# A change to a kernel

A Trainium2 kernel in Tile. Each change is traced through the code before it is run; then its result is given, and at the end why.

## The inputs

From the reference program:

~~~python
kernel_name = 'mk_adj_resnorm_d4_adj_128_c7d676'
~~~

The reference program's inputs, by name, type and shape:

~~~text
x: float32 [2708, 128]
adj: float32 [2708, 2708]
L0_gnn_W: float32 [128, 128]
L0_gnn_a: float32 [256, 1]
L1_gnn_W: float32 [128, 128]
L1_gnn_b: float32 [128]
L2_gnn_W: float32 [128, 128]
L2_gnn_a: float32 [64]
L3_gnn_msg_w: float32 [128, 256]
L3_gnn_msg_b: float32 [128]
L3_gnn_upd_w: float32 [128, 256]
L3_gnn_upd_b: float32 [128]
L3_gnn_ln_w: float32 [128]
L3_gnn_ln_b: float32 [128]
~~~

## The kernel

This version passes the check below. Parts that the changes do not touch are left out, as marked.

~~~python
from contextlib import ExitStack
import concourse.bass as bass
import concourse.tile as tile
from concourse import mybir
from concourse._compat import with_exitstack
from concourse.masks import make_identity
F32 = mybir.dt.float32
BF16 = mybir.dt.bfloat16
I32 = mybir.dt.int32
U32 = mybir.dt.uint32
AF = mybir.ActivationFunctionType
ALU = mybir.AluOpType
AX = mybir.AxisListType
PSUM = bass.MemoryType.PSUM
DRAM = bass.MemoryType.DRAM
P = 128
BANK = 512
LN_EPS = 1e-5
# ... lines 19 to 22 left out
HEADS = 4
SLOTS = 24
# ... lines 25 to 62 left out
):
    nc = tc.nc
    N, D = x.shape
    NB = -(-N // P)
    NF = N // P
    NP = NB * P
    NC = -(-N // BANK)
    HD = D // HEADS
    HSCALE = float(HD) ** -0.5
    RESIDENT = 4
    HALVES = (range(0, 3), range(3, NC))
    def rows(b):
        return min(P, N - b * P)
    def blk(b):
        return slice(b * P, (b + 1) * P)
    const = ctx.enter_context(tc.tile_pool(name="s_const", bufs=1))
    small = ctx.enter_context(tc.tile_pool(name="s_small", bufs=3))
    dram = ctx.enter_context(tc.tile_pool(name="s_dram", bufs=1, space=DRAM))
    W_ = 2 * D + 2 * HEADS + 2
    XD = const.tile([P, NB, W_], F32, name="XD")
    X = XD[:, :, :D]
    XP = XD[:, :, D : W_ - 2]
    H = XP[:, :, :D]
    DD = XD[:, :, W_ - 2 :]
    nc.gpsimd.memset(X[:, NF:, :], 0.0)
    for k in (slice(0, NF // 2), slice(NF // 2, NF)):
# ... lines 89 to 91 left out
    nc.sync.dma_start(X[: rows(NF), NF, :], x[NF * P :, :])
    TAB = const.tile([P, sum(w for _, w in TABLE)], F32, name="TAB")
    nc.scalar.dma_start(TAB, consts)
    part, at = {}, 0
# ... lines 96 to 98 left out
    ident = part["ident"]
    def load_row(q, t, src):
        q.dma_start(t, src.partition_broadcast(P))
    W0 = const.tile([P, D], F32, name="W0")
    nc.scalar.dma_start(W0, w0)
    A1 = const.tile([P, D], F32, name="A1")
    load_row(nc.scalar, A1, a0[:D, :].rearrange("d o -> (d o)"))
    DG = const.tile([P, NB], F32, name="DG")
    nc.scalar.dma_start(DG, diag)
# ... lines 108 to 114 stand in the diff
    nc.gpsimd.memset(AJI, 0.0)
    for h in range(HEADS):
        k = slice(h * HD, (h + 1) * HD)
        nc.gpsimd.dma_start(AJI[k, h : h + 1], a2[:HD, :])
        nc.gpsimd.dma_start(AJI[k, HEADS + h : HEADS + h + 1], a2[HD:, :])
    WD = const.tile([P, D], F32, name="WD")
    nc.gpsimd.dma_start(WD, msgT[D:, :])
    W3 = const.tile([P, 3 * D], F32, name="W3")
    nc.gpsimd.dma_start(W3[:, :D], msgT[:D, :])
# ... lines 124 to 128 left out
    for i, src in enumerate((msg_b, msg_b, upd_b)):
        nc.gpsimd.dma_start(BIAS[:1, i * D : (i + 1) * D], src.partition_broadcast(1))
    LN_W = const.tile([P, D], F32, name="LN_W")
    load_row(nc.gpsimd, LN_W, ln_w)
    LN_B = const.tile([P, D], F32, name="LN_B")
    load_row(nc.gpsimd, LN_B, ln_b)
    LT = const.tile([P, P], F32, name="LT")
    nc.gpsimd.tensor_copy(LT, part["lt"])
    ONES = const.tile([P, P], F32, name="ONES")
    nc.vector.memset(ONES, 1.0)
    LANE = const.tile([P, P], BF16, name="LANE")
    nc.gpsimd.tensor_copy(LANE, part["lane"])
    SUM = const.tile([P, NB], F32, name="SUM")
    HALF = const.tile([P, NB], F32, name="HALF")
    nc.gpsimd.memset(HALF, -0.5)
    FL = const.tile([P, 8], F32, name="FL")
    nc.gpsimd.memset(FL, 0.0)
    V = const.tile([P, NB, SLOTS], F32, name="V")
    nc.gpsimd.memset(V, 0.0)
    LIDX = const.tile([P, NB, SLOTS], U32, name="LIDX")
# ... lines 149 to 156 stand in the diff
        t = small.tile(shape, F32, name=f"rs_t{tag}")
        keep(nc.vector.tensor_scalar(
            y.bitcast(I32), v.bitcast(I32), -0.5, float(0x5F3759DF), ALU.mult, ALU.add
        ))
        for step in range(3):
            keep(nc.vector.scalar_tensor_tensor(t, y, -0.5, y, ALU.mult, ALU.mult))
# ... lines 163 to 190 stand in the diff
        t = ps.tile([P, BANK], F32, name=name)
        for i, b in enumerate(blocks):
            nc.tensor.transpose(t[:, blk(i)], b, ident)
        xt = small.tile([P, BANK], F32, name="xt")
        nc.scalar.copy(xt[:, : len(blocks) * P], t[:, : len(blocks) * P])
        return xt
    HAVE = const.tile([P, NB], F32, name="HAVE")
    CNT = const.tile([P, NB], F32, name="CNT")
    stage = ExitStack()
    lists = stage.enter_context(tc.tile_pool(name="s_lists", bufs=1))
    held = stage.enter_context(tc.tile_pool(name="s_held", bufs=1))
    S = lists.tile([P, NP], F32, name="S")
    nc.gpsimd.memset(S[:, N:], 0.0)
    ACC = lists.tile([P, NB, 4], F32, name="ACC")
    UW = lists.tile([P, NB, 4], BF16, name="UW")
    nc.vector.memset(UW[:, :, 3:4], 1.0)
    F4 = lists.tile([P, NB, 4], BF16, name="F4")
    nc.vector.memset(F4[:, :, 3:4], 1.0)
    f = lists.tile([P, NB], F32, name="f")
    resident = {}
    def parts(dst, src, pool, n):
        rest = pool.tile([P, n], F32, name=f"rest{n}")
        nc.vector.tensor_copy(dst[:, :, 0], src)
        nc.vector.tensor_tensor(rest, src, dst[:, :, 0], ALU.subtract)
        nc.vector.tensor_copy(dst[:, :, 1], rest)
        nc.vector.tensor_tensor(rest, rest, dst[:, :, 1], ALU.subtract)
        nc.vector.tensor_copy(dst[:, :, 2], rest)
    with (
        tc.tile_pool(name="s1", bufs=1) as one,
        tc.tile_pool(name="s1h", bufs=4) as stream,
        tc.tile_pool(name="s1b", bufs=2) as sb,
        tc.tile_pool(name="s1_ps", bufs=2, space=PSUM) as ps,
        tc.tile_pool(name="s1_w", bufs=1, space=PSUM) as pw,
    ):
# ... lines 225 to 229 left out
        for bs in groups(4):
            n = len(bs)
            g = slice(bs[0], bs[-1] + 1)
            xt = transposed([X[:, b, :] for b in bs], ps)
# ... lines 234 to 237 left out
            for i, b in enumerate(bs):
                junk = sb.tile([P, D], F32, name="junk")
# ... lines 240 to 243 left out
            for jb in bs:
# ... lines 245 to 249 left out
                    sign = stream.tile([P, N], BF16, name="hi")
# ... lines 251 to 253 left out
                    a = stream.tile([P, N], BF16, name="hi")
# ... lines 255 to 257 left out
                for ib in range(NB):
                    nc.tensor.matmul(
                        ws[:, ib, :], m[:r, blk(ib)], UW[:r, jb, :],
                        start=jb == 0 and ib == 0, stop=jb == NB - 1,
                        skip_group_check=True,
                    )
        t = ps.tile([P, BANK], F32, name="tr_ps")
# ... lines 265 to 275 left out
        ends = one.tile([P, 2], F32, name="ends")
# ... lines 277 to 279 left out
        t = ps.tile([P, BANK], F32, name="tr_ps")
        nc.tensor.transpose(t[:2, :P], ends, ident)
        top = one.tile([2, 1], F32, name="top")
# ... lines 283 to 289 left out
        nc.scalar.activation(f, e, AF.Exp, bias=neg[:, 0:1])
# ... lines 291 to 296 left out
    def order(ps, nat):
        K = 32
        room = [nat.tile([P, N - 1], F32, name="nat") for _ in range(2)]
        at = [0, 0]
# ... lines 301 to 314 left out
        shape = [P, NB, K]
        oh = table_of(space(0, NB * K, BF16), K)
        compare(oh, shape, deg, part["kk"])
        before = table_of(space(0, (NB + 1) * K, BF16), K)
# ... lines 319 to 330 left out
        t = ps.tile([P, BANK], F32, name="q_ps")[:, :K]
# ... lines 332 to 335 left out
        place = table_of(space(0, NB * K, F32), K)
# ... lines 337 to 345 left out
        hi = space(0, NB, F32).bitcast(I32)
        nc.vector.tensor_scalar(hi, ri, 7, None, ALU.logical_shift_right)
        nc.vector.tensor_scalar(ri, ri, P - 1, None, ALU.bitwise_and)
        hif = space(0, NB, F32)
        nc.vector.tensor_copy(hif, hi)
# ... lines 351 to 355 left out
        shape = [P, NB, NB]
        on = table_of(space(1, NB * NB, BF16), NB)
        compare(on, shape, hif, part["kk"][:, :NB])
        B = space(1, 2 * NB * NB, BF16).rearrange("p (b a k) -> p b a k", a=2, k=NB)
        nc.vector.tensor_tensor(
            B[:, :, 0, :], on, part["kk"][:, :NB].unsqueeze(2).to_broadcast(shape), ALU.mult
        )
        nc.vector.tensor_scalar(B[:, :, 1, :], on, part["part"], None, ALU.mult)
        t = ps.tile([P, BANK], F32, name="q_ps")[:, : 2 * NB]
# ... lines 365 to 367 left out
                start=b == 0, stop=b == NB - 1,
            )
        nc.vector.tensor_scalar(PERMF, t[:, :NB], float(P), None, ALU.mult)
        nc.vector.tensor_tensor(PERMF, PERMF, t[:, NB:], ALU.add)
        nc.vector.tensor_copy(PERM, PERMF)
        self1 = space(0, NB, F32)
        nc.vector.tensor_scalar(self1, DG, 0.0, None, ALU.is_gt)
        nc.vector.tensor_tensor(DD[:, :, 1], ACC[:, :, 3], self1, ALU.subtract)
# ... lines 376 to 389 stand in the diff
        def load(b):
            if b < NB:
                t = tiles[b] = nat.tile([P, N - 1], F32, name="nat")
# ... lines 393 to 409 stand in the diff
            t = tiles.pop(b)
            rounds = -(-CAPS[b] // 8)
            pieces = (1, 8, 16)[rounds - 1]
            if pieces == 1:
                pinned(nc.vector.max(V[:, b, 0:8], t))
                yield 1.0
            else:
                c = junk.tile([P, 16 * 8], F32, name="cand")[:, : 8 * pieces]
                for k in range(pieces):
                    at = slice((N - 1) * k // pieces, (N - 1) * (k + 1) // pieces)
                    pinned(nc.vector.max(c[:, 8 * k : 8 * k + 8], t[:, at]))
                for k in range(rounds):
                    o = V[:, b, 8 * k : 8 * k + 8]
                    pinned(nc.vector.max(o, c))
                    if k < rounds - 1:
                        pinned(nc.vector.match_replace(c, o, c, -1.0))
                yield 1.0 + 0.1 * rounds
            for k in range(rounds):
                s = slice(8 * k, 8 * k + 8)
# ... lines 429 to 436 stand in the diff
    TS = dram.tile([NP, W_], F32, name="TS")
    H2 = lists.tile([P, NB, D], F32, name="H2")
    with (
        tc.tile_pool(name="l_at", bufs=4) as stream,
        tc.tile_pool(name="l_nat", bufs=3) as nat,
        tc.tile_pool(name="l_junk", bufs=1) as junk,
        tc.tile_pool(name="l_s", bufs=2) as sb,
        tc.tile_pool(name="l_acc", bufs=3, space=PSUM) as pa,
        tc.tile_pool(name="l_z", bufs=1, space=PSUM) as pz,
        tc.tile_pool(name="l_t", bufs=2, space=PSUM) as pt,
    ):
        short = junk.tile([P, BANK], F32, name="short")
        nc.gpsimd.memset(short, 0.0)
        signs = [junk.tile([P, 3 * BANK], BF16, name=f"sign{i}") for i in range(2)]
        passes = entries(nat, junk)
        due = [0.0]
        def search(n):
            due[0] += n
            while due[0] > 0.0:
                done = next(passes, None)
                if done is None:
# ... lines 458 to 508 stand in the diff
            streamed = [jb for jb in range(NB) if jb not in resident]
            turn = streamed + sorted(resident) if h else sorted(resident) + streamed
            def product(n, jb, a, i):
# ... lines 512 to 529 stand in the diff
                else:
                    a = stream.tile([P, 3 * BANK], F32, name="ah")[:, : hi - lo]
                    nc.sync.dma_start(a[:r], adjT[jb * P : jb * P + r, lo:hi])
                if n < NB - (RESIDENT if h else 1):
                    for i in range(len(half)):
                        product(n, jb, a, i)
# ... lines 536 to 634 stand in the diff
    X3 = late.tile([P, NB, D], F32, name="X3")
    with (
        tc.tile_pool(name="l2", bufs=1) as one,
# ... lines 638 to 645 stand in the diff
                pinned(G_.indirect_dma_start(
                    ga[:, i, :], None, TA, bass.IndirectOffsetOnAxis(ap=LIDX[:, b, 0:1], axis=0)
                ))
        for k, bs in enumerate(sets):
            nc.sync.dma_start(
                OWN[:, bs[0] : bs[-1] + 1, :],
                TS[bs[0] * P : (bs[-1] + 1) * P, :].rearrange("(b p) c -> p b c", p=P),
            )
        XO = OWN[:, :, :D]
# ... lines 655 to 742 stand in the diff
        tc.tile_pool(name="l3", bufs=1) as one,
        tc.tile_pool(name="l3_g", bufs=4) as gp,
        tc.tile_pool(name="l3_w", bufs=2) as wp,
        tc.tile_pool(name="l3_o", bufs=3) as op,
        tc.tile_pool(name="l3_s", bufs=3) as sb,
        tc.tile_pool(name="l3_ps", bufs=2, space=PSUM) as ps,
    ):
        X3B = one.tile([P, NB, D], F32, name="X3B")
        pinned(V_.tensor_tensor(W3[:, D : 2 * D], W3[:, :D], WD, ALU.add))
        pinned(V_.tensor_tensor(X3B, X3, LN_B.unsqueeze(1).to_broadcast([P, NB, D]), ALU.add))
        def conditions():
            has = one.tile([P, NB, SLOTS], F32, name="has")
            pinned(V_.tensor_scalar(has, V, 0.0, None, ALU.is_gt))
            count = one.tile([P, NB], F32, name="count")
            for b in range(NB):
                pinned(V_.tensor_reduce(count[:, b : b + 1], has[:, b, : CAPS[b]], AX.X, ALU.add))
            pinned(V_.tensor_tensor(count, count, OWN[:, :, W_ - 1], ALU.not_equal))
            pinned(V_.tensor_reduce(FL[:, 4:5], count, AX.X, ALU.max))
            odd = one.tile([P, NB], F32, name="odd")
            pinned(V_.tensor_tensor(odd, CNT, HAVE, ALU.not_equal))
            pinned(V_.tensor_reduce(FL[:, 2:3], odd, AX.X, ALU.max))
            same = one.tile([P, NB, SLOTS - 1], F32, name="same")
            pinned(V_.tensor_tensor(same, V[:, :, 1:], V[:, :, : SLOTS - 1], ALU.is_equal))
            pinned(V_.tensor_tensor(same, same, V[:, :, 1:], ALU.mult))
            pinned(V_.tensor_reduce(FL[:, 3:4], same, AX.XY, ALU.max))
            gap = one.tile([P, NB], F32, name="gap")
            pinned(V_.tensor_tensor(gap, V[:, :, 0], OWN[:, :, W_ - 2], ALU.max))
            pinned(V_.tensor_tensor(gap, gap, V[:, :, 1], ALU.subtract))
            pinned(V_.tensor_scalar(gap, gap, 4e-7, None, ALU.is_lt))
            pinned(V_.scalar_tensor_tensor(gap, PERMF, float(N), gap, ALU.is_lt, ALU.mult))
# ... lines 773 to 785 left out
        place = {k: (i, k - lo) for i, (lo, hi) in enumerate(SETS) for k in range(lo, hi)}
        ys, sums, mids, Gs, Ms, Ws, ready = {}, {}, {}, {}, {}, {}, []
# ... lines 788 to 822 left out
        def update(k):
# ... lines 824 to 832 left out
            if not j:
                ys[i] = op.tile([P, 4, D], F32, name="yo")
                sums[i] = op.tile([P, 4, 2], F32, name="mv")
# ... lines 836 to 845 left out
        def norms(i):
            lo, hi = SETS[i]
# ... lines 848 to 873 left out
        def stores(k):
            while ready and ready[0][0] <= k:
                _, b, h = ready.pop(0)
# ... lines 877 to 923 left out
):
    nc = tc.nc
    N, D = x.shape
    NB = -(-N // P)
    NF = N // P
    NC = -(-N // BANK)
    HD = D // HEADS
    HSCALE = float(HD) ** -0.5
    def rows(b):
        return min(P, N - b * P)
    def cols(c):
        return slice(c * BANK, min(N, (c + 1) * BANK))
    const = ctx.enter_context(tc.tile_pool(name="const", bufs=1))
    small = ctx.enter_context(tc.tile_pool(name="small", bufs=4))
    dram = ctx.enter_context(tc.tile_pool(name="scratch", bufs=1, space=DRAM))
    ident = const.tile([P, P], F32, name="ident")
    make_identity(nc, ident)
    X = const.tile([P, NB, D], F32, name="X")
    XT = const.tile([P, N], F32, name="XT")
    H = const.tile([P, NB, D], F32, name="H")
# ... lines 944 to 947 left out
    def load_row(src, name):
        t = const.tile([P, D], F32, name=name)
        nc.sync.dma_start(t, src.partition_broadcast(P))
        return t
# ... lines 952 to 958 left out
    W1 = load_weight(w1T, "W1")
    W2 = load_weight(w2, "W2")
# ... lines 961 to 964 left out
    B1 = load_row(b1, "B1")
# ... lines 966 to 987 left out
    def normalise(Y):
        v = small.tile([P, NB], F32, name="ln_v")
        nc.vector.tensor_scalar(v, MV[:, :, 1], LN_EPS, None, ALU.add)
        rstd = small.tile([P, NB], F32, name="ln_r")
        inverse_sqrt(rstd, v, [P, NB])
        for b in range(NB):
            r = rows(b)
            nc.vector.tensor_scalar(
                Y[:r, b, :], Y[:r, b, :], MV[:r, b, 0:1], rstd[:r, b : b + 1],
                ALU.subtract, ALU.mult,
            )
# ... lines 999 to 1001 left out
            t = ps.tile([P, BANK], F32, name="tr_ps")
# ... lines 1003 to 1007 left out
    def project(b, w, ps, name="pj_ps"):
# ... lines 1009 to 1037 left out
    with (
        tc.tile_pool(name="l0a", bufs=1) as sb,
        tc.tile_pool(name="l0a_ps", bufs=2, space=PSUM) as ps,
# ... lines 1041 to 1052 left out
    with (
        tc.tile_pool(name="l0b", bufs=3) as sb,
        tc.tile_pool(name="l0b_ps", bufs=1, space=PSUM) as ps,
    ):
        acc = ps.tile([2, NC * BANK], F32, name="e_ps")
        for b in range(NB):
            r = rows(b)
            at = sb.tile([P, N], F32, name="at")
# ... lines 1061 to 1077 left out
    with (
        tc.tile_pool(name="l0c_e", bufs=1) as eb,
        tc.tile_pool(name="l0c", bufs=2) as sb,
        tc.tile_pool(name="l0c_t", bufs=3, space=PSUM) as ps,
        tc.tile_pool(name="l0c_o", bufs=2, space=PSUM) as pso,
    ):
# ... lines 1084 to 1087 left out
        for b in range(NB):
# ... lines 1089 to 1098 left out
            top = small.tile([P, 1], F32, name="top")
# ... lines 1100 to 1107 left out
            pt = sb.tile([P, NB, P], F32, name="pt")
# ... lines 1109 to 1121 left out
    dinv = const.tile([P, NB], F32, name="dinv")
    with (
        tc.tile_pool(name="l1", bufs=3) as sb,
        tc.tile_pool(name="l1s", bufs=1) as one,
    ):
        d1 = one.tile([P, NB], F32, name="d1")
# ... lines 1128 to 1146 left out
                at = sb.tile([P, N], F32, name="at")
# ... lines 1148 to 1218 left out
                    top = small.tile([P, 1], F32, name="top")
# ... lines 1220 to 1228 left out
                    pt = sb.tile([P, NB, P], F32, name="pt")
# ... lines 1230 to 1247 left out
        S = H
# ... lines 1249 to 1274 left out
                    row = db.tile([P, N], F32, name="row")
# ... lines 1276 to 1346 left out
    arrays, args = {}, []
# ... lines 1348 to 1363 left out
~~~

## The check

Each version is built for the chip and then run in the instruction-level simulator with its race detector on. The run must end, and the outputs must be finite and agree with the reference within bounds. A version can fail by a data race, a semaphore race, a deadlock, NaN or inf, wrong values, a read of memory that it has not written, or a refusal by the build. The simulator fills memory that was never written with NaN and refuses most reads of bytes that still belong to an earlier tile. Tile gives a tile its slot at its first write; tiles of one tag take their slots in the order in which the code first writes them, while other ready work may be reordered; a deadlock over slots is found when the kernel is built.

## Change 1, to the kernel above

~~~diff
--- before.py
+++ after.py
@@ -108,7 +108,8 @@
     W1 = const.tile([P, D], F32, name="W1")
     nc.gpsimd.dma_start(W1, w1T)
     B1 = const.tile([P, D], F32, name="B1")
-    load_row(nc.gpsimd, B1, b1)
+    nc.gpsimd.memset(B1, 0.0)
+    nc.gpsimd.dma_start(B1[:1, :], b1.partition_broadcast(1))
     W2 = const.tile([P, D + 2 * HEADS], F32, name="W2")
     nc.gpsimd.dma_start(W2[:, :D], w2)
     AJI = const.tile([P, 2 * HEADS], F32, name="AJI")
@@ -149,8 +150,17 @@
     PERM = const.tile([P, NB], U32, name="PERM")
     PERMF = const.tile([P, NB], F32, name="PERMF")
     RANK = const.tile([P, NB], U32, name="RANK")
+    V_, S_, T_, G_ = nc.vector, nc.scalar, nc.tensor, nc.gpsimd
+    newest = {}
     def pinned(i):
-        tc.keep_in_program_order(i)
+        e = i.ins.engine
+        if e in newest:
+            tc.add_manual_dep(
+                i.ins, newest[e].name,
+                mybir.DependencyInfo(mybir.DependencyClass.NoSync, mybir.DependencyReason.DATA),
+                reason="order",
+            )
+        newest[e] = i.ins
         return i
     def rsqrt(dst, v, shape, tag, keep=lambda i: i):
         y = small.tile(shape, F32, name=f"rs_y{tag}")
@@ -163,28 +173,32 @@
             keep(nc.vector.tensor_tensor(t, t, v, ALU.mult))
             to = dst if step == 2 else y
             keep(nc.vector.scalar_tensor_tensor(to, t, 1.5, y, ALU.add, ALU.mult))
-    def normalise(dst, src, bs):
+    def norm_sums(bs):
         n = len(bs)
         mean = small.tile([P, n], F32, name=f"ln_a{n}")
-        pinned(nc.gpsimd.tensor_scalar(mean, SUM[:, bs[0] : bs[-1] + 1], -1.0 / D, None, ALU.mult))
         low = small.tile([P, n], F32, name=f"ln_b{n}")
-        pinned(nc.gpsimd.tensor_scalar(low, mean, float(D) ** -0.5, None, ALU.mult))
         var = small.tile([P, n], F32, name=f"ln_v{n}")
-        for i in range(n):
-            junk = small.tile([P, D], F32, name="squares")
-            nc.scalar.activation(
-                junk, src[i], AF.Square, bias=low[:, i : i + 1], scale=float(D) ** -0.5,
-                accum_out=var[:, i : i + 1],
-            )
         rstd = small.tile([P, n], F32, name=f"ln_r{n}")
-        pinned(nc.gpsimd.tensor_scalar(var, var, LN_EPS, None, ALU.add))
-        pinned(nc.gpsimd.tensor_tensor(rstd, var, HALF[:, :n], ALU.pow))
         away = small.tile([P, n], F32, name=f"ln_m{n}")
-        pinned(nc.gpsimd.tensor_tensor(away, mean, rstd, ALU.mult))
-        for i in range(n):
-            nc.scalar.activation(
-                dst[i], src[i], AF.Identity, bias=away[:, i : i + 1], scale=rstd[:, i : i + 1]
-            )
+        pinned(G_.tensor_scalar(mean, SUM[:, bs[0] : bs[-1] + 1], -1.0 / D, None, ALU.mult))
+        pinned(G_.tensor_scalar(low, mean, float(D) ** -0.5, None, ALU.mult))
+        def squares():
+            for i, b in enumerate(bs):
+                junk = small.tile([P, D], F32, name="squares")
+                pinned(S_.activation(
+                    junk, X[:, b, :], AF.Square, bias=low[:, i : i + 1], scale=float(D) ** -0.5,
+                    accum_out=var[:, i : i + 1],
+                ))
+            pinned(G_.tensor_scalar(var, var, LN_EPS, None, ALU.add))
+            pinned(G_.tensor_tensor(rstd, var, HALF[:, :n], ALU.pow))
+            pinned(G_.tensor_tensor(away, mean, rstd, ALU.mult))
+        def norm():
+            for i, b in enumerate(bs):
+                pinned(S_.activation(
+                    X[:, b, :], X[:, b, :], AF.Identity, bias=away[:, i : i + 1],
+                    scale=rstd[:, i : i + 1],
+                ))
+        return squares, norm
     def groups(n):
         return [range(b, min(b + n, NB)) for b in range(0, NB, n)]
     def transposed(blocks, ps, name="tr_ps"):
@@ -376,14 +390,15 @@
         nc.vector.tensor_copy(DD[:, :, 0], DG)
     def degrees(ps, dinv, bs):
         n = len(bs)
-        g = slice(bs[0], bs[-1] + 1)
         t = ps.tile([P, BANK], F32, name="q_ps")[:, : 2 * n].rearrange("p (b k) -> p b k", k=2)
         for i, b in enumerate(bs):
-            nc.tensor.matmul(t[:, i, :], S[:, blk(b)], ONES[:, :2], start=True, stop=True)
-        d1 = small.tile([P, n], F32, name=f"d1{n}")
-        nc.vector.tensor_scalar(d1, t[:, :, 0], 1.0, 1e-30, ALU.add, ALU.max)
-        pinned(nc.gpsimd.tensor_tensor(dinv[:, g], d1, HALF[:, :n], ALU.pow))
-    IX = lists.tile([P, NB, SLOTS], U32, name="IX")
+            pinned(T_.matmul(t[:, i, :], S[:, blk(b)], ONES[:, :2], start=True, stop=True))
+        def rest():
+            d1 = small.tile([P, n], F32, name=f"d1{n}")
+            pinned(V_.tensor_scalar(d1, t[:, :, 0], 1.0, 1e-30, ALU.add, ALU.max))
+            pinned(G_.tensor_tensor(dinv[:, bs[0] : bs[-1] + 1], d1, HALF[:, :n], ALU.pow))
+        return rest
+    IX = const.tile([P, NB, SLOTS], U32, name="IX")
     nc.gpsimd.memset(IX, 0)
     def entries(nat, junk):
         tiles = {}
@@ -393,17 +408,13 @@
                 pinned(nc.gpsimd.indirect_dma_start(
                     t, None, adjo, bass.IndirectOffsetOnAxis(ap=PERM[:, b : b + 1], axis=0)
                 ))
-        def columns(bs):
+        def firsts(bs):
             g = slice(bs[0], bs[-1] + 1)
-            shape = [P, len(bs), SLOTS]
-            j = small.tile(shape, F32, name="jf")
-            nc.vector.tensor_copy(j, IX[:, g, :])
-            up = small.tile(shape, F32, name="up")
-            nc.vector.tensor_tensor(
-                up, j, PERMF[:, g].unsqueeze(2).to_broadcast(shape), ALU.is_ge
-            )
-            nc.vector.tensor_tensor(j, j, up, ALU.add)
-            nc.vector.tensor_copy(LIDX[:, g, :], j)
+            j = small.tile([P, NB], F32, name="jf")[:, g]
+            up = small.tile([P, NB], F32, name="up")[:, g]
+            pinned(V_.tensor_copy(j, IX[:, g, 0]))
+            pinned(V_.tensor_tensor(up, j, PERMF[:, g], ALU.is_ge))
+            pinned(V_.tensor_tensor(LIDX[:, g, 0], j, up, ALU.add))
         for b in range(3):
             load(b)
         for b in range(NB):
@@ -429,8 +440,8 @@
                 pinned(nc.vector.max_index(IX[:, b, s], V[:, b, s], t))
                 if k == rounds - 1:
                     load(b + 3)
-                    if b % 4 == 3 or b == NB - 1:
-                        columns(range(b - b % 4, b + 1))
+                    if b == 15 or b == NB - 1:
+                        firsts(range(0 if b == 15 else 16, b + 1))
                 yield 1.0
     dinv = lists.tile([P, NB], F32, name="dinv")
     TA = dram.tile([NP, D + HEADS], F32, name="TA")
@@ -458,51 +469,81 @@
                     break
                 due[0] -= done
         def scaled(jb):
-            nc.scalar.activation(H[:, jb, :], H[:, jb, :], AF.Copy, scale=f[:, jb : jb + 1])
-        waiting = []
-        def places():
-            while waiting:
-                b = waiting.pop(0)
-                i = pinned(nc.gpsimd.indirect_dma_start(
-                    TS, bass.IndirectOffsetOnAxis(ap=RANK[:, b : b + 1], axis=0), XD[:, b, :], None
+            pinned(S_.activation(H[:, jb, :], H[:, jb, :], AF.Copy, scale=f[:, jb : jb + 1]))
+        def finish(layer, bs, sT):
+            n = len(bs)
+            g = slice(bs[0], bs[-1] + 1)
+            o = pt.tile([P, BANK], F32, name="o_ps")
+            for j in range(n):
+                pinned(T_.transpose(o[:, blk(j)], sT[:, blk(j)], ident))
+            yield
+            if layer:
+                y = sb.tile([P, 4, D], F32, name="y1")
+                for j, b in enumerate(bs):
+                    pinned(S_.activation(
+                        y[:, j, :], o[:, blk(j)], AF.Relu, scale=dinv[:, b : b + 1]
+                    ))
+            for j, b in enumerate(bs):
+                pinned(V_.scalar_tensor_tensor(
+                    X[:, b, :], y[:, j, :] if layer else o[:, blk(j)],
+                    1.0 if layer else RZ[:, b : b + 1], X[:, b, :], ALU.mult, ALU.add,
+                    accum_out=SUM[:, b : b + 1],
                 ))
-                tc.declare_no_dep(i.ins, group="TS", reason="each row has a place of its own")
-                tc.add_to_no_dep_group("TS", i.ins)
-        def before1(bs):
-            xs = [X[:, b, :] for b in bs]
-            normalise(xs, xs, bs)
-            xt = transposed(xs, pt, "o_ps")
-            t = pt.tile([P, BANK], F32, name="q_ps").rearrange("p (b k) -> p b k", k=D)
-            for i, b in enumerate(bs):
-                nc.tensor.matmul(t[:, i, :], xt[:, blk(i)], W1, start=True, stop=True)
-            n = len(bs)
-            y = small.tile([P, 4, D], F32, name="h1")
-            nc.vector.tensor_tensor(
-                y[:, :n], t[:, :n], B1.unsqueeze(1).to_broadcast([P, n, D]), ALU.add
-            )
-            for i, b in enumerate(bs):
-                nc.scalar.activation(H2[:, b, :], y[:, i, :], AF.Copy, scale=dinv[:, b : b + 1])
-        def before2(bs):
-            xs = [X[:, b, :] for b in bs]
-            normalise(xs, xs, bs)
-            places()
-            xt = transposed(xs, pt, "o_ps")
-            for k in range(0, len(bs), 2):
-                b2 = bs[k : k + 2]
-                n = len(b2)
-                t = pt.tile([P, BANK], F32, name="q_ps")[:, : 2 * (D + 2 * HEADS)]
-                t = t.rearrange("p (b k) -> p b k", k=D + 2 * HEADS)
-                for i, b in enumerate(b2):
-                    nc.tensor.matmul(t[:, i, :], xt[:, blk(b - bs[0])], W2, start=True, stop=True)
-                nc.scalar.copy(XP[:, b2[0] : b2[-1] + 1, :], t[:, :n, :])
-            nc.sync.dma_start(
-                TA[bs[0] * P : (bs[-1] + 1) * P, :].rearrange("(b p) c -> p b c", p=P),
-                XP[:, bs[0] : bs[-1] + 1, : D + HEADS],
-            )
-            g = slice(bs[0], bs[-1] + 1)
-            nc.vector.tensor_tensor(X[:, g, :], X[:, g, :], H[:, g, :], ALU.add)
-            waiting.extend(bs)
-        def half_of(layer, h, weights, each, finish):
+            squares, norm = norm_sums(bs)
+            yield
+            yield
+            squares()
+            yield
+            yield
+            norm()
+            yield
+            o = pt.tile([P, BANK], F32, name="o_ps")
+            for j, b in enumerate(bs):
+                pinned(T_.transpose(o[:, blk(j)], X[:, b, :], ident))
+            yield
+            xt = small.tile([P, BANK], F32, name="xt")
+            pinned(S_.copy(xt[:, : n * P], o[:, : n * P]))
+            yield
+            if layer:
+                K = D + 2 * HEADS
+                ts = []
+                for k in range(0, n, 2):
+                    m = min(2, n - k)
+                    t = pt.tile([P, BANK], F32, name="q_ps")[:, : 2 * K]
+                    ts.append((k, m, t.rearrange("p (b k) -> p b k", k=K)))
+                    for i in range(m):
+                        pinned(T_.matmul(
+                            ts[-1][2][:, i, :], xt[:, blk(k + i)], W2, start=True, stop=True
+                        ))
+                yield
+                for k, m, t in ts:
+                    b = bs[0] + k
+                    pinned(S_.copy(XP[:, b : b + m, :], t[:, :m, :]))
+                yield
+                yield
+                nc.sync.dma_start(
+                    TA[bs[0] * P : (bs[-1] + 1) * P, :].rearrange("(b p) c -> p b c", p=P),
+                    XP[:, g, : D + HEADS],
+                )
+                for b in bs:
+                    i = G_.indirect_dma_start(
+                        TS, bass.IndirectOffsetOnAxis(ap=RANK[:, b : b + 1], axis=0),
+                        XD[:, b, :], None,
+                    )
+                    tc.declare_no_dep(i.ins, group="TS", reason="each row has a place of its own")
+                    tc.add_to_no_dep_group("TS", i.ins)
+            else:
+                t = pt.tile([P, BANK], F32, name="q_ps").rearrange("p (b k) -> p b k", k=D)
+                for i in range(n):
+                    pinned(T_.matmul(t[:, i, :], ONES, B1, start=True, stop=False))
+                    pinned(T_.matmul(t[:, i, :], xt[:, blk(i)], W1, start=False, stop=True))
+                yield
+                for i, b in enumerate(bs):
+                    pinned(S_.activation(
+                        H2[:, b, :], t[:, i, :], AF.Copy, scale=dinv[:, b : b + 1]
+                    ))
+            yield
+        def half_of(layer, h, weights, each, end, later):
             half = HALVES[h]
             lo, hi = half[0] * BANK, min(N, (half[-1] + 1) * BANK)
             acc = [pa.tile([P, BANK], F32, name="acc") for _ in half]
@@ -512,18 +553,22 @@
                 k = slice((half[i] * BANK) - lo, min(N, (half[i] + 1) * BANK) - lo)
                 w = k.stop - k.start
                 own = layer == 1 and jb in range(half[i] * 4, half[i] * 4 + 4)
-                nc.tensor.matmul(
+                pinned(T_.matmul(
                     acc[i][:, :w], weights[: rows(jb), jb, :], a[: rows(jb), k],
                     start=n == 0, stop=n == NB - 1 and not own,
-                )
+                ))
                 if own:
                     k = blk(jb - half[i] * 4)
-                    nc.tensor.matmul(
+                    pinned(T_.matmul(
                         acc[i][:, k.start : min(k.stop, w)], weights[: rows(jb), jb, :],
                         ident[: rows(jb), : rows(jb)], start=False, stop=n == NB - 1,
-                    )
+                    ))
+            steps = [(2 + 5 * i, finish(*args)) for i, args in enumerate(later)]
             last = []
             for n, jb in enumerate(turn):
+                now = [s for k, s in steps if k <= n]
+                for s in now:
+                    next(s, None)
                 r = rows(jb)
                 if jb in resident:
                     a = resident[jb][:, lo:hi]
@@ -536,99 +581,94 @@
                 else:
                     last.append((n, jb, a))
                 each(n, jb, a, lo, hi)
-            ends = []
+                for s in now:
+                    next(s, None)
+            ends, drain = [], []
+            def step():
+                for s in list(drain):
+                    if next(s, 0) == 0 or next(s, 0) == 0:
+                        drain.remove(s)
             for i, c in enumerate(half):
                 for n, jb, a in last:
                     product(n, jb, a, i)
                 w = min(N, (c + 1) * BANK) - c * BANK
                 sT = short if w < BANK else sb.tile([P, BANK], F32, name="sT", bufs=3)
-                nc.scalar.copy(sT[:, :w], acc[i][:, :w])
-                ends.append((range(c * 4, min(NB, c * 4 + 4)), sT))
-                if h and i:
-                    finish(*ends[i - 1])
-            if h:
-                finish(*ends[-1])
-                return []
+                pinned(S_.copy(sT[:, :w], acc[i][:, :w]))
+                ends.append((layer, range(c * 4, min(NB, c * 4 + 4)), sT))
+                if h and layer:
+                    step()
+                    drain.append(finish(*ends[-1]))
+            end()
+            while drain:
+                step()
             return ends
+        RZ = lists.tile([P, NB], F32, name="RZ")
         later = []
-        RZ = lists.tile([P, NB], F32, name="RZ")
-        def finish0(bs, sT):
-            o = pt.tile([P, BANK], F32, name="o_ps")
-            for j, b in enumerate(bs):
-                nc.tensor.transpose(o[:, blk(j)], sT[:, blk(j)], ident)
-            for j, b in enumerate(bs):
-                nc.vector.scalar_tensor_tensor(
-                    X[:, b, :], o[:, blk(j)], RZ[:, b : b + 1], X[:, b, :], ALU.mult, ALU.add,
-                    accum_out=SUM[:, b : b + 1],
-                )
-            before1(bs)
-        def finish1(bs, sT):
-            o = pt.tile([P, BANK], F32, name="o_ps")
-            for j, b in enumerate(bs):
-                nc.tensor.transpose(o[:, blk(j)], sT[:, blk(j)], ident)
-            for j, b in enumerate(bs):
-                y = small.tile([P, D], F32, name="y1")
-                nc.scalar.activation(y, o[:, blk(j)], AF.Relu, scale=dinv[:, b : b + 1])
-                nc.vector.scalar_tensor_tensor(
-                    X[:, b, :], y, 1.0, X[:, b, :], ALU.mult, ALU.add,
-                    accum_out=SUM[:, b : b + 1],
-                )
-            before2(bs)
         for jb in range(2):
             scaled(jb)
         for h, half in enumerate(HALVES):
             blocks = range(half[0] * 4, min(NB, half[-1] * 4 + 4))
-            wide = (half[-1] - half[0] + 1) * BANK
             z = pz.tile([P, 12, 4], F32, name="z")
-            def each0(n, jb, a, lo, hi, z=z, blocks=blocks, h=h):
+            behind, more = [], []
+            def pattern(z=z, blocks=blocks, behind=behind):
+                n, jb, m = behind.pop()
+                r = rows(jb)
+                for i in range(len(blocks)):
+                    pinned(T_.matmul(
+                        z[:, i, :], m[:r, blk(i)], F4[:r, jb, :],
+                        start=n == 0 and i == 0, stop=n == NB - 1, skip_group_check=True,
+                    ))
+            def each0(n, jb, a, lo, hi, h=h, behind=behind, pattern=pattern, more=more):
                 r = rows(jb)
                 if h == 0 and jb + 2 < NB:
                     scaled(jb + 2)
                 m = signs[n % 2]
                 if h and n < 2:
                     nc.gpsimd.memset(m[:, hi - lo :], 0.0)
-                nc.scalar.activation(m[:r, : hi - lo], a[:r], AF.Sign)
-                for i in range(len(blocks)):
-                    nc.tensor.matmul(
-                        z[:, i, :], m[:r, blk(i)], F4[:r, jb, :],
-                        start=n == 0 and i == 0, stop=n == NB - 1, skip_group_check=True,
-                    )
+                pinned(S_.activation(m[:r, : hi - lo], a[:r], AF.Sign))
+                if behind:
+                    pattern()
+                behind.append((n, jb, m))
                 if h == 0 and n == 0:
                     order(pt, nat)
                 if jb not in resident:
-                    pinned(nc.vector.tensor_tensor(S[:r, lo:hi], S[:r, lo:hi], a[:r], ALU.add))
-                elif h == 0 and jb:
-                    b = S[:, :N] if jb > 1 else resident[0]
-                    pinned(nc.vector.tensor_tensor(S[:, :N], b, resident[jb], ALU.add))
+                    first = jb == RESIDENT
+                    s = resident[0][:r, lo:hi] if first else S[:r, lo:hi]
+                    pinned(V_.tensor_tensor(S[:r, lo:hi], s, a[:r], ALU.add))
+                b = {9: 1, 13: 2, 17: 3}.get(n, 0) if h == 0 else jb if jb in resident else 0
+                if b:
+                    pinned(V_.tensor_tensor(
+                        S[:, lo:hi], S[:, lo:hi], resident[b][:, lo:hi], ALU.add
+                    ))
+                if h == 1 and n == 3:
+                    more.append(degrees(pt, dinv, range(0, HALVES[1][0] * 4)))
                 if h == 1 and n == 4:
-                    degrees(pt, dinv, range(0, HALVES[1][0] * 4))
-                if h or n >= 7:
-                    search(0.6)
-                if later and n % 4 == 2 and n > 2:
-                    finish0(*later.pop(0))
-                if n == NB - 1:
-                    g = slice(blocks[0], blocks[-1] + 1)
-                    sums = RZ[:, g]
-                    nb = len(blocks)
-                    nc.vector.tensor_copy(CNT[:, g], z[:, :nb, 3])
-                    nc.vector.tensor_reduce(sums, z[:, :nb, 0:3], AX.X, ALU.add)
-                    nc.vector.tensor_scalar(sums, sums, 1e-30, None, ALU.max)
-                    nc.vector.reciprocal(sums, sums)
-                    if h:
-                        degrees(pt, dinv, blocks)
-            later = half_of(0, h, H, each0, finish0)
+                    more.pop()()
+                if h or n >= 8:
+                    search(0.62)
+            def end0(z=z, blocks=blocks, pattern=pattern):
+                pattern()
+                g = slice(blocks[0], blocks[-1] + 1)
+                sums = RZ[:, g]
+                nb = len(blocks)
+                pinned(V_.tensor_copy(CNT[:, g], z[:, :nb, 3]))
+                pinned(V_.tensor_reduce(sums, z[:, :nb, 0:3], AX.X, ALU.add))
+                pinned(V_.tensor_scalar(sums, sums, 1e-30, None, ALU.max))
+                pinned(V_.reciprocal(sums, sums))
+            later = half_of(0, h, H, each0, end0, later)
         for h, half in enumerate(HALVES):
-            def each1(n, jb, a, lo, hi, h=h):
-                if not h or n < NB - RESIDENT:
-                    search(0.85)
-                if later and n % 4 == 2:
-                    finish1(*later.pop(0))
-            later = half_of(1, h, H2, each1, finish1)
-        for _ in passes:
-            pass
-        places()
+            more = []
+            def each1(n, jb, a, lo, hi, h=h, more=more):
+                if h == 0 and n == 2:
+                    more.append(degrees(pt, dinv, range(HALVES[1][0] * 4, NB)))
+                if h == 0 and n == 3:
+                    more.pop()()
+                search(0.87)
+            def end1():
+                for _ in passes:
+                    pass
+            later = half_of(1, h, H2, each1, end1 if h else lambda: None, later)
     stage.close()
-    V_, S_, T_, G_ = nc.vector, nc.scalar, nc.tensor, nc.gpsimd
     TD = dram.tile([NP, D], F32, name="TD")
     late = ctx.enter_context(tc.tile_pool(name="late", bufs=1))
     OWN = late.tile([P, NB, W_], F32, name="OWN")
@@ -638,8 +678,8 @@
         tc.tile_pool(name="l2b", bufs=2) as sb,
         tc.tile_pool(name="l2_ps", bufs=2, space=PSUM) as ps,
     ):
-        sets = (range(0, 5), range(5, 11), range(11, 16), range(16, 20), range(20, NB))
-        gas, sums, shares = {}, {}, {}
+        sets = (range(0, 6), range(6, 12), range(12, 18), range(18, NB))
+        gas = {}
         for k, bs in enumerate(sets):
             ga = gas[k] = one.tile([P, len(bs), D + HEADS], F32, name=f"ga{k}")
             for i, b in enumerate(bs):
@@ -655,88 +695,142 @@
         PO = OWN[:, :, D : 2 * D]
         SJ = OWN[:, :, 2 * D : 2 * D + HEADS]
         SI = OWN[:, :, 2 * D + HEADS : W_ - 2]
+        j = one.tile([P, NB, SLOTS - 1], F32, name="jc")
+        up = one.tile([P, NB, SLOTS - 1], F32, name="uc")
+        pinned(V_.tensor_copy(j, IX[:, :, 1:]))
+        pinned(V_.tensor_tensor(
+            up, j, PERMF.unsqueeze(2).to_broadcast([P, NB, SLOTS - 1]), ALU.is_ge
+        ))
+        pinned(V_.tensor_tensor(LIDX[:, :, 1:], j, up, ALU.add))
+        WC = one.tile([P, D], F32, name="WC")
+        C = one.tile([P, D], F32, name="C")
+        pinned(V_.tensor_scalar(C, ident, 1.0 / D, None, ALU.subtract))
+        t = ps.tile([P, BANK], F32, name="tr_ps")
+        pinned(T_.matmul(t[:, :D], C, WD, start=True, stop=True))
+        pinned(S_.copy(WC, t[:, :D]))
         AM = one.tile([P, NB, 2], F32, name="AM")
         pinned(V_.tensor_scalar(AM[:, :, 1], V[:, :, 0], 1.0, MASK, ALU.subtract, ALU.mult))
         E = one.tile([P, NB, 2, HEADS], F32, name="E")
-        def scores(k):
-            bs = sets[k]
-            n = len(bs)
-            g = slice(bs[0], bs[-1] + 1)
-            ga = gas[k]
-            e = E[:, g]
+        mid = [None] * len(sets)
+        def scaled_scores(k, i):
+            g = slice(sets[k][0], sets[k][-1] + 1)
+            e = E[:, g, i, :]
+            pinned(V_.scalar_tensor_tensor(
+                e, e, HSCALE, AM[:, g, i].unsqueeze(2).to_broadcast([P, len(sets[k]), HEADS]),
+                ALU.mult, ALU.add,
+            ))
+        def own_scores(k):
+            g = slice(sets[k][0], sets[k][-1] + 1)
             pinned(V_.tensor_scalar(
                 AM[:, g, 0], OWN[:, g, W_ - 2], 1.0, MASK, ALU.subtract, ALU.mult
             ))
-            pinned(V_.tensor_tensor(e[:, :, 0, :], SJ[:, g], SI[:, g], ALU.add))
-            pinned(V_.tensor_tensor(e[:, :, 1, :], ga[:, :, D:], SI[:, g], ALU.add))
-            for i in range(2):
-                pinned(V_.scalar_tensor_tensor(
-                    e[:, :, i, :], e[:, :, i, :], HSCALE,
-                    AM[:, g, i].unsqueeze(2).to_broadcast([P, n, HEADS]), ALU.mult, ALU.add,
-                ))
-            top = sb.tile([P, 6, HEADS], F32, name="top")[:, :n]
+            pinned(V_.tensor_tensor(E[:, g, 0, :], SJ[:, g], SI[:, g], ALU.add))
+            scaled_scores(k, 0)
+            pinned(V_.tensor_tensor(XO[:, g], XO[:, g], PO[:, g], ALU.add))
+        def shares(k):
+            n = len(sets[k])
+            g = slice(sets[k][0], sets[k][-1] + 1)
+            e = E[:, g]
+            pinned(V_.tensor_tensor(e[:, :, 1, :], gas[k][:, :, D:], SI[:, g], ALU.add))
+            scaled_scores(k, 1)
+            top = sb.tile([P, 6, HEADS], F32, name="top", bufs=3)[:, :n]
             pinned(V_.tensor_tensor(top, e[:, :, 0, :], e[:, :, 1, :], ALU.max))
             pinned(V_.tensor_tensor(
                 e, e, top.unsqueeze(2).to_broadcast([P, n, 2, HEADS]), ALU.subtract
             ))
-            p = sb.tile([P, 6, 2, HEADS], F32, name="p")[:, :n]
+            p = sb.tile([P, 6, 2, HEADS], F32, name="p", bufs=3)[:, :n]
             pinned(S_.activation(p, e, AF.Exp))
-            v = ga[:, :, :D]
+            v = gas[k][:, :, :D]
             pinned(V_.tensor_tensor(v, v, PO[:, g], ALU.subtract))
+            mid[k] = top, p
+        def rows2(k):
+            bs = sets[k]
+            n = len(bs)
+            g = slice(bs[0], bs[-1] + 1)
+            top, p = mid[k]
+            v = gas[k][:, :, :D]
             pinned(V_.tensor_tensor(top, p[:, :, 0, :], p[:, :, 1, :], ALU.add))
             pinned(V_.reciprocal(top, top))
             pinned(V_.tensor_tensor(top, top, p[:, :, 1, :], ALU.mult))
-            v = v.rearrange("p n (h c) -> p n h c", h=HEADS)
+            vh = v.rearrange("p n (h c) -> p n h c", h=HEADS)
             pinned(V_.tensor_tensor(
-                v, v, top.unsqueeze(3).to_broadcast([P, n, HEADS, HD]), ALU.mult
+                vh, vh, top.unsqueeze(3).to_broadcast([P, n, HEADS, HD]), ALU.mult
             ))
-            pinned(V_.tensor_tensor(XO[:, g], XO[:, g], ga[:, :, :D], ALU.add))
-            t = sums[k] = sb.tile([P, 4, 6], F32, name="sums")[:, :, :n]
+            pinned(V_.tensor_tensor(XO[:, g], XO[:, g], v, ALU.add))
+            ts = []
+            for lo in range(0, n, 4):
+                some = bs[lo : lo + 4]
+                t = ps.tile([P, BANK], F32, name="tr_ps")
+                for i, b in enumerate(some):
+                    pinned(T_.transpose(t[:, blk(i)], XO[:, b, :], ident))
+                ts.append((lo, len(some), t))
+            t = sb.tile([P, 4, 6], F32, name="sums", bufs=3)[:, :, :n]
             pinned(V_.tensor_reduce(t[:, 0], XO[:, g], AX.X, ALU.add))
             pinned(V_.tensor_scalar(t[:, 0], t[:, 0], -1.0 / D, None, ALU.mult))
             pinned(V_.tensor_scalar(t[:, 1], t[:, 0], float(D) ** -0.5, None, ALU.mult))
+            mid[k] = ts, t
+        def squares(k):
+            bs = sets[k]
+            ts, t = mid[k]
             for i, b in enumerate(bs):
                 junk = small.tile([P, D], F32, name="squares")
                 pinned(S_.activation(
                     junk, XO[:, b, :], AF.Square, bias=t[:, 1, i : i + 1], scale=float(D) ** -0.5,
                     accum_out=t[:, 2, i : i + 1],
                 ))
-        def rows3(k):
-            bs = sets[k]
-            n = len(bs)
-            t = sums.pop(k)
+            zs = []
+            for lo, m, tr in ts:
+                xt = small.tile([P, BANK], F32, name="xt")
+                pinned(S_.copy(xt[:, : m * P], tr[:, : m * P]))
+                z = ps.tile([P, 4, D], F32, name="d_ps")
+                for i in range(m):
+                    pinned(T_.matmul(z[:, i, :], xt[:, blk(i)], WC, start=True, stop=True))
+                zs.append((lo, m, z))
+            mid[k] = zs, t
+        def roots(k):
+            n = len(sets[k])
+            zs, t = mid[k]
             pinned(V_.tensor_scalar(t[:, 2], t[:, 2], LN_EPS, None, ALU.add))
             rsqrt(t[:, 3], t[:, 2], [P, n], f"2_{n}", pinned)
             pinned(V_.tensor_tensor(t[:, 0], t[:, 0], t[:, 3], ALU.mult))
+        def rows3(k):
+            bs = sets[k]
+            zs, t = mid[k]
+            yd = sb.tile([P, 6, D], F32, name="yd")
+            for lo, m, z in zs:
+                for i in range(m):
+                    pinned(S_.activation(
+                        yd[:, lo + i, :], z[:, i, :], AF.Copy, scale=t[:, 3, lo + i : lo + i + 1]
+                    ))
             for i, b in enumerate(bs):
+                i = G_.indirect_dma_start(
+                    TD, bass.IndirectOffsetOnAxis(ap=PERM[:, b : b + 1], axis=0), yd[:, i, :], None
+                )
+                tc.declare_no_dep(i.ins, group="TD", reason="each row has a place of its own")
+                tc.add_to_no_dep_group("TD", i.ins)
+        def norm3(k):
+            zs, t = mid[k]
+            for i, b in enumerate(sets[k]):
                 pinned(S_.activation(
                     X3[:, b, :], XO[:, b, :], AF.Identity, bias=t[:, 0, i : i + 1],
                     scale=t[:, 3, i : i + 1],
                 ))
-            yd = sb.tile([P, 6, D], F32, name="yd")
-            for lo in range(0, n, 4):
-                some = bs[lo : lo + 4]
-                m = len(some)
-                t = ps.tile([P, BANK], F32, name="tr_ps")
-                for i, b in enumerate(some):
-                    pinned(T_.transpose(t[:, blk(i)], X3[:, b, :], ident))
-                xt = small.tile([P, BANK], F32, name="xt")
-                pinned(S_.copy(xt[:, : m * P], t[:, : m * P]))
-                t = ps.tile([P, 4, D], F32, name="d_ps")
-                for i in range(m):
-                    pinned(T_.matmul(t[:, i, :], xt[:, blk(i)], WD, start=True, stop=True))
-                pinned(S_.copy(yd[:, lo : lo + m, :], t[:, :m, :]))
-            for i, b in enumerate(bs):
-                i = pinned(G_.indirect_dma_start(
-                    TD, bass.IndirectOffsetOnAxis(ap=PERM[:, b : b + 1], axis=0), yd[:, i, :], None
-                ))
-                tc.declare_no_dep(i.ins, group="TD", reason="each row has a place of its own")
-                tc.add_to_no_dep_group("TD", i.ins)
-        scores(0)
-        for k in range(len(sets)):
-            if k + 1 < len(sets):
-                scores(k + 1)
-            rows3(k)
+        last = len(sets) - 1
+        for k in range(last + 1):
+            own_scores(k)
+        shares(0)
+        for k in range(last + 1):
+            rows2(k)
+            if k < last:
+                shares(k + 1)
+            squares(k)
+            if k:
+                roots(k - 1)
+                rows3(k - 1)
+        roots(last)
+        rows3(last)
+        for k in range(last + 1):
+            norm3(k)
     TURN = tuple(range(17)) + (19, 17, 20, 18, 21)
     SETS = ((0, 4), (4, 8), (8, 12), (12, 16), (16, 19), (19, 22))
     with (
~~~

### Trace

1. The diff, in order.
- B1 becomes zeros with `b1` in partition 0.
- `pinned` becomes a per-engine chain of NoSync edges through `newest`.
- `normalise` splits into `norm_sums`, which returns `squares` and `norm`.
- `degrees` returns `rest`. `IX` moves to `const`. `columns` becomes `firsts`, which writes LIDX slot 0 only.
- `finish` is a generator for both layers, using tags `o_ps`, `q_ps`, `xt`, `y1` and the TA/TS DMAs.
- `half_of` gains `steps`, `drain` and `end`.
- `each0` delays the sign matmuls by one trip and starts S from `resident[0]`.
- Layer 2 has 4 sets, `WC`, `jc`/`uc`, tags `top`, `p` and `sums` with `bufs=3`, and functions `own_scores`, `shares`, `rows2`, `squares`, `roots`, `rows3`, `norm3`.

2. B1. The memset covers [128, D], then row 0 is loaded. `matmul(t[:, i, :], ONES, B1, start=True, stop=False)` sums 128 rows of B1, 127 of them zero, so each output row is b1. The W1 matmul then adds with `start=False`. The four groups in the bank run one after another on a pinned queue, so a later start clears only bits of finished groups. By the Trainium skill's PSUM page, clearing touches bits and not data. The values hold.

3. S. Is it written before the first `S + a`? In h=0 the turn is 0, 1, 2, 3, 4..., so n=4 is jb=4 and takes `resident[0][:r, lo:hi]` as source. Residents 1, 2, 3 are added at n=9, 13, 17. In h=1 the turn begins at jb=4, and residents 1, 2, 3 come at n=19, 20, 21. Every block enters exactly once. `degrees` for blocks 0..11 is at h=1, n=3, after half 0 is complete. Blocks 12..21 are handled in layer 1, n=2. Nothing is missing.

4. `signs` and z. At trip n the signs go to `signs[n % 2]`, and `pattern()` reads the entry of trip n-1, the other buffer. `end0` flushes the last one before the z reads. z has one slot; half 1 writes it first at n=1, after the reads of `end0` in half 0. This is consistent.

5. `finish` against its inputs. Generators begin at n=2, 7 and 12 and take two steps a trip. In layer 0 the tenth step writes H2: n=6, 11 and 16. dinv for 0..11 is written at n=4 of h=1, and dinv for 12..21 at n=3 of layer 1 h=0, both before use. In layer 1 h=0, H2 of block 12 is used at n=12 (written n=6), block 16 at n=16 (written n=11), block 20 at n=20 (written n=16). The order closes the question.

6. PSUM slots in that stage: acc 3, z 1, `o_ps` 2, `q_ps` 2, eight banks in all. Can the drain starve `o_ps`? Each `step` runs steps 1/2, 7/8 or 9/10 as pairs, so each bank is written and emptied before the next generator moves. Two `q_ps` tiles are written in step 9 and copied out in step 10. `degrees` holds one `q_ps` from n=3 to n=4 in layer 0 and n=2 to n=3 in layer 1, while the first W2 or W1 tiles come at n=6. No cycle arises.

7. The removed `X += H` reappears as `XO[:, g] + PO[:, g]` in `own_scores`, where PO is the H part of the same row of TS. `shares` subtracts the same PO from the gathered rows. The algebra is kept. LIDX slots 1.. are written from `IX[:, :, 1:]`, and IX now outlives `stage.close()`.

8. Layer 2, PSUM. `d_ps` has 2 slots. squares(0) writes two z tiles (lo=0 and 4, n=6), read in rows3(0), which is coded after squares(1). Do the z matmuls of squares(1) block? They wait for rows3(0), whose ScalarE instructions follow only the `xt` copies of squares(1). Those copies need `xt` slots freed by matmuls of set 0 and by nothing later. roots(0) on VectorE does not need the waiting matmuls. So TensorE waits, ScalarE proceeds, and the slots come free.

9. Layer 2, `sums`. The line is `t = sb.tile([P, 4, 6], F32, name="sums", bufs=3)[:, :, :n]`, one per `rows2(k)`. `sets` is `(range(0, 6), range(6, 12), range(12, 18), range(18, NB))`, so k = 0..3 and four tiles are made. What is the last access of each? `mid[k] = ts, t`, then `mid[k] = zs, t` keeps the same tile. `norm3(k)` reads `bias=t[:, 0, i : i + 1]` and `scale=t[:, 3, i : i + 1]`. `norm3` is called only in the closing loop, after `rows3(last)`.

10. The slots by hand. rows2(0) takes slot 0, rows2(1) slot 1, rows2(2) slot 2. At rows2(3) the first write, `tensor_reduce(t[:, 0], XO[:, g], AX.X, ALU.add)`, needs one of three slots. sums(0) is released only after norm3(0), sums(1) after norm3(1), sums(2) after norm3(2).

11. Could the scheduler run norm3(0) early? Its ScalarE activations are `pinned`, so each has an edge from the newest ScalarE instruction. norm3(0) therefore comes after every activation of squares(3) and rows3(3). squares(3) reads `bias=t[:, 1, i : i + 1]` of sums(3) and writes `t[:, 2]` of it. The cycle is: reduce of rows2(3) waits for the slot of sums(0); that waits for norm3(0); that follows squares(3) on ScalarE; that needs rows2(3)'s reduce. norm3(1) and norm3(2) come later still in the same chain, so no other slot opens. Nothing in the four sets avoids the fourth tile.

12. Remaining places. `top` and `p` have three slots and die in rows2(k), one step after shares(k). `yd` has two slots, freed by scatters that wait on nothing later. WC is written before squares(0). Since C = I - 1/D is symmetric, C·WD centres the rows before rstd scales them, which matches the old normalised product. These hold.

13. Ranking. No earlier certain fault was found in operands or values. The `sums` cycle does not depend on timing: four live tiles in three slots, with the releasing readers chained behind a user of the fourth. It is met while the kernel is being built, before any value exists. The forecast is a deadlock over slots.

Verdict before the run: it deadlocks (chance of passing: 3 in 100).

### Result

The version deadlocked.

~~~text
DeadlockException: Deadlock detected!
Tile sums_3447 (needed by I-3448, InstTensorReduce from kernel.py::768) is waiting for a slot of tag 'sums' (without tag= or offset=, a tile's tag is its name) of pool 'l2b' (bufs=3); all of that tag's slots are held by sums_3225, sums_3274, sums_3362.
If the tiles on a line above must be live at the same time, raise bufs= for their tag or give some of them another tag.
  line 1449, in kernel: with tile.TileContext(nc) as tc:
~~~

## Trying a fix

Steps 9 to 11 found this fault: `sums_3447`, wanted by `InstTensorReduce` I-3448, is the fourth set's tile, and `sums_3225`, `sums_3274` and `sums_3362` hold the three slots of `l2b`. The repair tried here supplies a fourth slot; `norm3` stays deferred.

~~~diff
--- before.py
+++ after.py
@@ -765,5 +765,5 @@
                     pinned(T_.transpose(t[:, blk(i)], XO[:, b, :], ident))
                 ts.append((lo, len(some), t))
-            t = sb.tile([P, 4, 6], F32, name="sums", bufs=3)[:, :, :n]
+            t = sb.tile([P, 4, 6], F32, name="sums", bufs=4)[:, :, :n]
             pinned(V_.tensor_reduce(t[:, 0], XO[:, g], AX.X, ALU.add))
             pinned(V_.tensor_scalar(t[:, 0], t[:, 0], -1.0 / D, None, ALU.mult))
~~~

Four sets make four `sums` tiles, so with four slots no first write waits for `norm3`. The extra slot holds 4 * 6 fp32 values, 96 bytes a partition before padding, which is a small risk for space. `top` and `p` end in `rows2`, and the two `d_ps` slots are emptied by `rows3` without waiting on later work. What remains is a value fault or race that the deadlock hid, chiefly in the new scatters and the reworked layers. Chance of passing: 83 in 100.

The patched version passed the check.

The run confirms that a fourth `sums` slot lets the kernel build, and that no second fault shows in this check; the patched version was not run on a chip. The patch cures the fault for the check: each set owns its tile, and no order is added. It gives up 96 bytes a partition before padding and no part of the change. The value faults and races that the forecast still allowed did not appear.

## Why change 1 failed

A tag's slots must cover all tiles that are live at once, and a reader pinned behind a user of the tile that waits for a slot cannot free that slot in time; this follows from the slot rule stated with the check and from the edges that `pinned` adds. Before the change, `rows3(k)` was the last reader of its set's tile and ran before `scores(k + 2)`, so two tiles were live at most and the pool's two slots sufficed.

On a chip. The build stops while the instructions are being ordered, so no program exists and nothing reaches a chip.

The trace in hindsight. The forecast was right, and steps 9 to 11 decided it. The patched version changes one line and keeps all the rest, so it passes with what steps 2 to 7 and 12 examined: B1, S, z, `finish` and WC raise no fault in this check. The conclusion of step 8 holds as well: two `d_ps` slots beside four `sums` slots were run and passed. Its words "follow only the `xt` copies of squares(1)" are too narrow, since the `pinned` chain also puts the `Exp` of `shares(2)` and the `Square` activations of `squares(1)` before `rows3(0)`; neither needs the waiting matmuls.

To carry over. When a software-pipelined change moves the last reader of a per-set tile into a closing loop after all sets, count the sets against `bufs` of its tag, and check whether pinned engine order puts the releasing reader behind a user of the tile that waits for its slot.
